# A change to a kernel

A Trainium2 kernel in raw Bass. Each change is traced through the code before it is run; then its result is given, and at the end why.

## The inputs

From the reference program:

~~~python
kernel_name = 'mk_xattn_ffn_d1_seqx_r4_ac5f2b'
~~~

The reference program's inputs, by name, type and shape:

~~~text
x: float32 [128, 128, 256]
ctx_1024: float32 [128, 128, 256]
L0_xattn_Wq: float32 [256, 256]
L0_xattn_bq: float32 [256]
L0_xattn_Wkv: float32 [256, 512]
L0_xattn_bkv: float32 [512]
L0_xattn_Wo: float32 [256, 256]
L0_xattn_bo: float32 [256]
L0_ffn_w_router: float32 [256]
L0_ffn_w_block: float32 [256, 256]
~~~

## The kernel

This version passes the check below. Parts that the changes do not touch are left out, as marked.

~~~python
import math
from contextlib import ExitStack
import concourse.bass as bass
from concourse import mybir
def cross_attention_routed_ffn(
    nc: bass.Bass,
    x: bass.AP,
    ctx_in: bass.AP,
    w_q: bass.AP,
    b_q: bass.AP,
    w_kv: bass.AP,
    b_kv: bass.AP,
    w_o: bass.AP,
    b_o: bass.AP,
    w_router: bass.AP,
    w_block: bass.AP,
    out: bass.AP,
):
    f32 = mybir.dt.float32
    f32r = mybir.dt.float32r
    ALU = mybir.AluOpType
    ACT = mybir.ActivationFunctionType
    AX = mybir.AxisListType
    B, T, E = x.shape
    H = 16
    D = E // H
    P = 128
    C = E // P
    J = 4
    KEEP = int(T * 0.75)
    DROP = T - KEEP
    EPS = 1e-5
    LOWEST = -3.4028234663852886e38
    SCALE = 1.0 / D ** 0.5
    assert T == P and E == C * P and B % 16 == 0 and DROP % 8 == 0
    GROUP = 8
    R = 16
    CUBIC = 0.044715
    SLOPE = (2.0 / math.pi) ** 0.5
    ZW = E + 2
    TINY = 2.0 ** -126
    ctx = ExitStack()
    with ctx:
        def sb(name, shape, dt=f32):
            return ctx.enter_context(nc.sbuf_tensor(name, shape, dt))
        def sem(name):
            return ctx.enter_context(nc.semaphore(name))
        x_sb = sb("x_sb", [P, R, E])
        c_sb = sb("c_sb", [P, 8, E])
        xhat = sb("xhat", [P, 4, E])
        t_hi = sb("t_hi", [P, 4, 2, C, 2 * T], f32r)
        t_lo = sb("t_lo", [P, 4, 2, C, 2 * T], f32r)
        q_raw = sb("q_raw", [P, 2, C, 2, T])
        q_eo = sb("q_eo", [P, 2, 2, C, 2, T])
        k_sb = sb("k_sb", [P, 2, C, 2 * T])
        v_sb = sb("v_sb", [P, 2, E])
        v_pad = sb("v_pad", [P, 2, H // 2, 3, D])
        e_sb = sb("e_sb", [P, 4, J, C, 2, T])
        o_sb = sb("o_sb", [P, 2, E])
        x1_sb = sb("x1_sb", [P, R, E])
        xt_hi = sb("xt_hi", [P, 2, E], f32r)
        xt_lo = sb("xt_lo", [P, 2, E], f32r)
        z_sb = sb("z_sb", [P, R, ZW])
        g_sb = sb("g_sb", [P, 4, E])
        w_hi = {n: sb(f"w_{n}_hi", [P, C, E], f32r) for n in "qkv"}
        w_lo = {n: sb(f"w_{n}_lo", [P, C, E], f32r) for n in "qkv"}
        w_o_sb = sb("w_o_sb", [P, C, E])
        w_z_sb = sb("w_z_sb", [P, C, ZW])
        w_z_hi = sb("w_z_hi", [P, C, ZW], f32r)
        w_z_lo = sb("w_z_lo", [P, C, ZW], f32r)
        bq_sb = sb("bq_sb", [P, C])
        bk_sb = sb("bk_sb", [P, C])
        bv_sb = sb("bv_sb", [P, E])
        bo_sb = sb("bo_sb", [P, E])
        ident = sb("ident", [P, P])
        minus_mean = sb("minus_mean", [P, P])
        minus_half = sb("minus_half", [P, 2])
        head_mask = sb("head_mask", [P, 2])
        bq_even_odd = sb("bq_even_odd", [P, 2, C])
        st1 = sb("st1", [P, R // 2, 6])
        neg_m1 = sb("neg_m1", [P, R])
        ve1 = sb("ve1", [P, R])
        rstd1 = sb("rstd1", [P, R])
        st2 = sb("st2", [P, R // 2, 6])
        st2_one = sb("st2_one", [P, 2, 6])
        ve2 = sb("ve2", [P, R])
        rstd2 = sb("rstd2", [P, R])
        neg_max = sb("neg_max", [P, 4, H])
        sums = sb("sums", [P, 4, C, 2, 2])
        recip = sb("recip", [P, 4, H])
        cand = sb("cand", [GROUP, T])
        top8 = sb("top8", [GROUP, 8])
        keep_row = sb("keep_row", [P, T])
        half_keep = sb("half_keep", [P, 2, GROUP])
        drop_rstd = sb("drop_rstd", [P, 2, GROUP])
        alpha = sb("alpha", [P, 2, GROUP])
        beta = sb("beta", [P, 2, GROUP])
        index_after = sb("index_after", [P, T])
        is_lower = sb("is_lower", [P, 4, T])
        lower = sb("lower", [P, R])
        last_half_keep = sb("last_half_keep", [P, R])
        last_drop_rstd = sb("last_drop_rstd", [P, R])
        last_alpha = sb("last_alpha", [P, R])
        last_beta = sb("last_beta", [P, R])
        count_mean_m2 = "p g (q k) -> p (g q) k"
        mean1 = st1[:, :, :].rearrange(count_mean_m2, q=2)[:, :, 1]
        m2_1 = st1[:, :, :].rearrange(count_mean_m2, q=2)[:, :, 2]
        mean2 = st2[:, :, :].rearrange(count_mean_m2, q=2)[:, :, 1]
        m2_2 = st2[:, :, :].rearrange(count_mean_m2, q=2)[:, :, 2]
        mean_var_one = st2[:, :, :].rearrange(count_mean_m2, q=2)[:, :, 1:3]
        raw = z_sb[:, :, :].rearrange("p b e -> p (b e)")
        raw_w, at = {}, 0
        for n in "qkv":
            raw_w[n] = raw[:, at:at + C * E].rearrange("p (c e) -> p c e", c=C)
            at += C * E
        ps_s = ctx.enter_context(nc.psum_tensor("ps_s", [P, J + 1, C, 2, T], f32))
        ps_t = ctx.enter_context(nc.psum_tensor("ps_t", [P, 512], f32))
        ps_a = ctx.enter_context(nc.psum_tensor("ps_a", [P, 512], f32))
        ps_q = ctx.enter_context(nc.psum_tensor("ps_q", [P, 512], f32))
        ps_attn, ps_v, ps_proj = ps_a[:, 0:E], ps_a[:, E:2 * E], ps_a[:, E:2 * E]
        ps_xt = ps_q[:, 0:E]
        ps_z = ps_t[:, 0:ZW]
        ps_fifth = ps_s[:, J, :, :, :].rearrange("p c q t -> p (c q t)")
        ps_cand, ps_keep, ps_mean = ps_fifth[0:GROUP, 0:T], ps_fifth[:, T:2 * T], ps_a[:, 0:ZW]
        def bank(b, j):
            return J if j == 0 and b % 2 == 1 else j
        def score_bank(j):
            return ps_s[:, j, :, :, :].rearrange("p c q t -> p (c q t)")
        RANKED = B - R
        RANKS_OF_SLOT = {B - 5: (B - 16, B - 15), B - 4: (B - 14, B - 13), B - 3: (B - 12, B - 11, B - 10),
                         B - 2: (B - 9, B - 8), B - 1: (B - 7, B - 6)}
        def ranked_through(s):
            return sum(len(v) for n, v in RANKS_OF_SLOT.items() if n <= s)
        def rank_tile(b):
            for s, batches in RANKS_OF_SLOT.items():
                if b in batches:
                    k = batches.index(b)
                    return score_bank(bank(s - 1, 0))[:, k * T:(k + 1) * T]
            return score_bank(J if b == B - 2 else 0)[:, 0:T]
        def attention_tile(b):
            return score_bank({B - 2: 1, B - 1: J}[b])[:, 0:E] if b >= B - 2 else ps_attn
        def projection_tile(b):
            return {B - 3: ps_q[:, 0:E], B - 1: score_bank(1)[:, 0:E]}.get(b, ps_proj)
        def x1_tile(b):
            return score_bank(3)[:, 0:E] if b in (B - 3, B - 1) else ps_xt
        def product_tile(b):
            return score_bank(2)[:, 0:ZW] if b in (B - 4, B - 2) else ps_z
        def finals_of_slot(s):
            if s <= B - 6:
                return (s - R,)
            return tuple(b for b in (B - 21 + 2 * (s - B + 5), B - 20 + 2 * (s - B + 5)))
        def inputs_bank(b):
            return ps_a if b in (1, 3) else ps_t
        def keys_bank(b):
            return ps_fifth if b == 0 else ps_q
        def stripes(b):
            return (b // 4 + b // 2 % 2) * 128
        def has(b):
            return 0 <= b < B
        def upto(b):
            return min(b + 1, B)
        def pair(b):
            return b % R // 2
        def landed(b):
            return b // R * 16 + 16
        x_in = [sem(f"x_in{i}") for i in range(8)]
        c_in = [sem(f"c_in{i}") for i in range(8)]
        stored = [sem(f"stored{i}") for i in range(8)]
        w_in = {n: sem(f"w_{n}_in") for n in "qkvoz"}
        qk_bias_in, vo_bias_in = sem("qk_bias_in"), sem("vo_bias_in")
        const_ready = sem("const_ready")
        mask_step = sem("mask_step")
        v_pad_zero = sem("v_pad_zero")
        bq_scaled, head_mask_ready, bq_even_odd_ready = sem("bq_scaled"), sem("head_mask_r"), sem("bq_eo_r")
        w_hi_ready = {n: sem(f"w_{n}_hi_ready") for n in "qkv"}
        w_lo_ready = {n: sem(f"w_{n}_lo_ready") for n in "qkv"}
        w_mean_mm, w_z_ready = sem("w_mean_mm"), sem("w_z_ready")
        w_z_hi_ready, w_z_lo_ready = sem("w_z_hi_ready"), sem("w_z_lo_ready")
        st1_ready, ve1_ready, rstd1_ready = sem("st1_r"), sem("ve1_r"), sem("rstd1_r")
        st2_ready, ve2_ready, rstd2_ready = sem("st2_r"), sem("ve2_r"), sem("rstd2_r")
        st2_one_ready, mean_var_one_ready = sem("st2_one_r"), sem("mean_var_one_r")
        xhat_ready = sem("xhat_ready")
        xb_ready = sem("xb_ready")
        t_mm = sem("t_mm")
        t_hi_ready = sem("t_hi_ready")
        t_lo_ready = sem("t_lo_ready")
        q_mm = sem("q_mm")
        q_raw_ready = sem("q_raw_ready")
        q_eo_zero = sem("q_eo_zero")
        q_eo_in = [sem(f"q_eo_in{i}") for i in range(2)]
        k_mm = sem("k_mm")
        k_ready = sem("k_ready")
        s_mm = [sem(f"s_mm{j}") for j in range(J)]
        max_ready = [sem(f"max_ready{j}") for j in range(J)]
        exp_ready = [sem(f"exp_ready{j}") for j in range(J)]
        recip_ready, recip_23_ready = sem("recip_ready"), sem("recip_23_ready")
        v_mm = sem("v_mm")
        v_ready = sem("v_ready")
        v_pad_ready = sem("v_pad_ready")
        a_mm = sem("a_mm")
        o_ready = sem("o_ready")
        o_mm = sem("o_mm")
        x1_ready = sem("x1_ready")
        xt_mm = sem("xt_mm")
        xt_hi_ready = sem("xt_hi_ready")
        xt_ready = sem("xt_ready")
        z_mm = sem("z_mm")
        z_ready = sem("z_ready")
        square_ready = sem("square_ready")
        factor_ready = sem("factor_ready")
        cubic_ready = sem("cubic_ready")
        tanh_ready = sem("tanh_ready")
        gelu_ready, gelu_sum_ready = sem("gelu_ready"), sem("gelu_sum_ready")
        score_mm = sem("score_mm")
        cand_ready = sem("cand_ready")
        top_found = sem("top_found")
        top_dropped = sem("top_dropped")
        keep_row_ready = sem("keep_row_ready")
        keep_mm = sem("keep_mm")
        keep_col_ready = sem("keep_col_ready")
        beta_ready = sem("beta_ready")
        u_ready, u_act_ready = sem("u_ready"), sem("u_act_ready")
        square_act_ready, gelu_dve_ready = sem("square_act_ready"), sem("gelu_dve_ready")
        final_ready = sem("final_ready")
        index_step, index_after_ready = sem("index_step"), sem("index_after_ready")
        z_act_ready = sem("z_act_ready")
        rank_mm, rank_ready = sem("rank_mm"), sem("rank_ready")
        last_drop_ready, last_beta_ready = sem("last_drop_ready"), sem("last_beta_ready")
        block = ctx.enter_context(nc.Block())
        U_ON_ACT = tuple(range(B - 9, B))
        SQUARE_ON_ACT, GELU_ON_DVE, PRODUCT_ON_ACT = B - 5, B - 6, B - 4
        def u_on_act(b):
            return sum(1 for n in U_ON_ACT if n <= b)
        @block.sync
        def _(sp):
            def load_x(b):
                if b % 2 == 0 and has(b):
                    if has(b - R):
                        sp.wait_ge(x1_ready, upto(b + 1 - R))
                    sp.dma_start(x_sb[:, b % R:b % R + 2, :],
                                 x[b:b + 2, :, :].rearrange("b t e -> t b e")).then_inc(x_in[pair(b)], 16)
            def load_c(b):
                if b % 2 == 0 and has(b):
                    if has(b - 8):
                        sp.wait_ge(t_mm, upto(b - 7))
                    sp.dma_start(c_sb[:, b % 8:b % 8 + 2, :],
                                 ctx_in[b:b + 2, :, :].rearrange("b t e -> t b e")).then_inc(c_in[pair(b)], 16)
            def store(b):
                if b % 2 == 0 and has(b):
                    sp.wait_ge(final_ready, upto(b + 1))
                    sp.dma_start(out[b:b + 2, :, :].rearrange("b t e -> t b e"),
                                 z_sb[:, b % R:b % R + 2, 0:E]).then_inc(stored[pair(b)], 16)
            def queries_even_odd(b):
                if b % 2 == 0 and b >= 2 and has(b):
                    n = (b // 2) % 2
                    if b == 2:
                        sp.wait_ge(q_eo_zero, 1)
                    sp.wait_ge(q_raw_ready, upto(b + 1))
                    if has(b - 4):
                        sp.wait_ge(s_mm[J - 1], upto(b - 3))
                    for par in range(2):
                        for j in range(J):
                            rows = slice(32 * j + D * par, 32 * j + D * par + D)
                            sp.dma_start(q_eo[rows, n, par, :, :, :], q_raw[rows, n, :, :, :]).then_inc(q_eo_in[n], 16)
            load_x(0)
            load_c(0)
            load_x(2)
            load_c(2)
            load_x(4)
            load_c(4)
            load_x(6)
            sp.dma_start(w_z_sb[:, :, 0:E], w_block.rearrange("(c p) e -> p c e", p=P)).then_inc(w_in["z"], 16)
            with nc.allow_non_contiguous_dma(reason="a vector of 256 elements, once"):
                sp.dma_start(w_z_sb[:, :, E:E + 1], w_router.rearrange("(c p a) -> p c a", p=P, a=1)).then_inc(w_in["z"], 16)
            sp.dma_start(bv_sb[:, :], b_kv[E:2 * E].rearrange("(a e) -> a e", a=1).to_broadcast([P, E])).then_inc(vo_bias_in, 16)
            sp.dma_start(bo_sb[:, :], b_o.rearrange("(a e) -> a e", a=1).to_broadcast([P, E])).then_inc(vo_bias_in, 16)
# ... lines 277 to 290 left out
        def _(pe):
            pe.wait_ge(const_ready, 1)
            def turn_identity(times):
                for n in range(times):
                    nc.tensor.transpose(ps_s[:, 0, 0, n % 2, :], ident[:, :], ident[:, :])
            turn_identity(24)
            def three_terms(dst, lhs, rhs):
                terms = [(a, b) for a, b in ((0, 0), (1, 0), (0, 1))]
                for c in range(C):
                    for n, (a, b) in enumerate(terms):
                        last = nc.tensor.matmul(dst, lhs(a, c), rhs(b, c), start=(c == 0 and n == 0),
                                                stop=(c == C - 1 and n == len(terms) - 1))
                return last
            def full_terms(dst, lhs, rhs):
                for c in range(C):
                    last = nc.tensor.matmul(dst, lhs(c), rhs(c), start=(c == 0), stop=(c == C - 1))
                return last
            def mean_of_block_weights():
                pe.wait_ge(w_in["z"], 32)
                pe.wait_ge(t_lo_ready, upto(3))
                full_terms(ps_mean, lambda c: minus_mean[:, :], lambda c: w_z_sb[:, c, :]).then_inc(w_mean_mm, 1)
            def pair_ready(b, settled=False):
                if b % 2 == 0 and has(b):
                    if b == 0:
                        pe.wait_ge(q_raw_ready, upto(b + 1))
                    else:
                        pe.wait_ge(q_eo_in[(b // 2) % 2], stripes(b))
                    if not settled:
                        pe.wait_ge(k_ready, upto(b + 1))
            def inputs_ready(b):
                if has(b):
                    pe.wait_ge(xhat_ready, upto(b))
                    if b % 2 == 0:
                        pe.wait_ge(c_in[pair(b)], landed(b))
# ... lines 325 to 342 left out
            def router_bank_free(b):
                if b % GROUP == 5 and has(b - 13) and b - 13 < RANKED:
                    pe.wait_ge(cand_ready, upto(b - 13 + 7))
                if b % GROUP == 1 and has(b - 17):
                    pe.wait_ge(keep_col_ready, upto(b - 17 + 7))
# ... lines 348 to 397 left out
            def rank_columns_of_slot(s):
                if s in RANKS_OF_SLOT:
                    pe.wait_ge(exp_ready[0], upto(s - 1))
                    for b in RANKS_OF_SLOT[s]:
                        rank_columns(b)
            def scaled_values_ready(b):
                pe.wait_ge(v_pad_ready, upto(b))
# ... lines 405 to 490 left out
            def candidates(b):
                if b % GROUP == 0 and has(b) and b < RANKED:
                    pe.wait_ge(z_ready, upto(b + 7))
                    pe.wait_ge(exp_ready[0], upto(b + 11))
                    r = b % R
                    nc.tensor.transpose(ps_cand, z_sb[:, r:r + GROUP, E], ident[:, :]).then_inc(score_mm, 8)
            def keep_columns(b):
                if b % GROUP == 0 and has(b) and b < RANKED:
                    pe.wait_ge(keep_row_ready, upto(b + 7))
                    pe.wait_ge(exp_ready[0], upto(b + 15))
                    nc.tensor.transpose(ps_keep, keep_row[:, :], ident[:, :]).then_inc(keep_mm, 8)
# ... lines 502 to 520 left out
            for s in range(2, B - 1):
                sure = 20 <= s < B - 8
                scores(s)
                transpose_inputs(s + 5, s > 2)
                values(s - 1)
                queries_or_keys(s + 2, 1, sure)
                queries_or_keys(s + 3, 0, sure)
                keep_columns(s - 16)
                candidates(s - 12)
                rank_columns_of_slot(s)
                projection(s - 2, sure)
                pair_ready(s + 1, sure)
                inputs_ready(s + 6)
                block_product(s - 4, sure)
                if sure:
                    scaled_values_ready(s - 1)
                transpose_x1(s - 3, sure)
                router_bank_free(s + 1)
                attention(s - 1, sure)
            scores(B - 1)
            values(B - 2)
# ... lines 542 to 563 left out
        def _(act):
            def weights_high(n):
                act.wait_ge(w_in[n], 16)
                nc.scalar.activation(w_hi[n][:, :, :], raw_w[n], ACT.Copy,
                                     scale=SCALE if n == "q" else 1.0).then_inc(w_hi_ready[n], 1)
            def block_weights_high():
                act.wait_ge(w_z_ready, 1)
                nc.scalar.copy(w_z_hi[:, :, :], w_z_sb[:, :, :]).then_inc(w_z_hi_ready, 1)
            def x1_high(b, settled=False):
                if has(b):
                    act.wait_ge(xt_mm, upto(b))
                    nc.scalar.copy(xt_hi[:, b % 2, :], x1_tile(b)).then_inc(xt_hi_ready, 1)
# ... lines 576 to 591 left out
            def inputs_high(b, settled=False):
                if has(b):
                    act.wait_ge(t_mm, upto(b))
                    if has(b - 8) and not settled:
                        act.wait_ge(v_mm, upto(b - 8))
                    n, h = (b // 2) % 4, b % 2
                    nc.scalar.copy(t_hi[:, n, :, :, h * T:(h + 1) * T].rearrange("p k c t -> p (k c) t"),
                                   inputs_bank(b)[:, :].rearrange("p (n t) -> p n t", t=T)).then_inc(t_hi_ready, 1)
            def attention_copy(b, settled=False):
                if has(b):
                    act.wait_ge(a_mm, upto(b))
                    if has(b - 2) and not settled:
                        act.wait_ge(o_mm, upto(b - 2))
                    nc.scalar.copy(o_sb[:, b % 2, :], attention_tile(b)).then_inc(o_ready, 1)
            def gelu_square(b):
# ... lines 607 to 614 left out
                nc.scalar.activation(g_sb[:, b % 4, :], z_sb[:, b % R, 0:E], ACT.Square).then_inc(square_act_ready, 1)
            def unprocessed(b):
                n, r = b - RANKED, b % R
                act.wait_ge(last_beta_ready, n + 1)
                act.wait_ge(xt_mm, upto(b))
                nc.scalar.activation(x1_sb[:, r, :], x1_sb[:, r, :], ACT.Identity, bias=last_beta[:, n:n + 1],
                                     scale=last_alpha[:, n:n + 1]).then_inc(u_act_ready, 1)
            def product_scaled(b):
                act.wait_ge(z_mm, upto(b))
                act.wait_ge(rstd2_ready, upto(b))
                if b % 2 == 0:
                    act.wait_ge(stored[pair(b)], landed(b - R))
                nc.scalar.activation(z_sb[:, b % R, :], product_tile(b), ACT.Copy,
                                     scale=rstd2[:, b % R:b % R + 1]).then_inc(z_act_ready, 1)
            def gelu_tanh(b):
                if has(b):
                    act.wait_ge(cubic_ready, upto(b))
                    nc.scalar.activation(g_sb[:, b % 4, :], g_sb[:, b % 4, :], ACT.Tanh, scale=SLOPE).then_inc(tanh_ready, 1)
# ... lines 633 to 665 left out
            for s in range(2, B):
                sure = 20 <= s < B - 1
                x1_high(s - 4, sure)
                exps(s - 1, 0, halves=(0,))
                attention_copy(s - 2, sure)
                exps(s - 1, 0, halves=(1,))
                gelu_tanh(s - 7)
                inputs_high(s + 5, sure)
                exps(s, 3, sure)
                exps(s, 2)
                exps(s, 1)
# ... lines 677 to 684 left out
            gelu_tanh(B - 6)
            product_scaled(B - 4)
            attention_copy(B - 1)
            gelu_square(B - 4)
            unprocessed(B - 9)
            unprocessed(B - 8)
            gelu_tanh(B - 5)
            unprocessed(B - 7)
            unprocessed(B - 6)
            product_scaled(B - 3)
            x1_high(B - 2)
            x1_high(B - 1)
            gelu_square(B - 3)
            gelu_tanh(B - 4)
            product_scaled(B - 2)
            gelu_square(B - 2)
            unprocessed(B - 5)
            product_scaled(B - 1)
            gelu_square(B - 1)
            gelu_tanh(B - 3)
            unprocessed(B - 4)
            gelu_tanh(B - 2)
            unprocessed(B - 3)
            unprocessed(B - 2)
            gelu_tanh(B - 1)
            unprocessed(B - 1)
        @block.vector
        def _(dve):
            def even_odd_mask():
                dve.wait_ge(const_ready, 1)
                nc.vector.tensor_reduce(head_mask[:, :], ident[:, :].rearrange("p (g q d) -> p q g d", q=2, d=D), AX.XY,
                                        ALU.add).then_inc(head_mask_ready, 1)
# ... lines 717 to 724 left out
            def weights_low(n):
                dve.wait_ge(w_hi_ready[n], 1)
                nc.vector.scalar_tensor_tensor(w_lo[n][:, :, :], raw_w[n], SCALE if n == "q" else 1.0,
                                               w_hi[n][:, :, :].bitcast(f32), ALU.mult,
                                               ALU.subtract).then_inc(w_lo_ready[n], 1)
            def centre_block_weights():
                dve.wait_ge(w_mean_mm, 1)
                for c in range(C):
                    last = nc.vector.tensor_tensor(w_z_sb[:, c, :], w_z_sb[:, c, :], ps_mean, ALU.add)
                last.then_inc(w_z_ready, 1)
            def maxima(b, j):
                if not has(b):
                    return
                dve.wait_ge(s_mm[j], upto(b))
                nc.vector.tensor_reduce(neg_max[:, b % 4, :].rearrange("p (c j q) -> p j c q", c=C, j=J)[:, j, :, :],
                                        ps_s[:, bank(b, j), :, :, :], AX.X, ALU.max, negate=True).then_inc(max_ready[j], 1)
            def block_weights_low():
                dve.wait_ge(w_z_hi_ready, 1)
                nc.vector.tensor_tensor(w_z_lo[:, :, :], w_z_sb[:, :, :], w_z_hi[:, :, :].bitcast(f32),
                                        ALU.subtract).then_inc(w_z_lo_ready, 1)
            def x1_low(b):
                if has(b):
                    dve.wait_ge(xt_hi_ready, upto(b))
                    nc.vector.tensor_tensor(xt_lo[:, b % 2, :], x1_tile(b), xt_hi[:, b % 2, :].bitcast(f32),
                                            ALU.subtract).then_inc(xt_ready, 1)
            def residual(b, settled=False):
                if has(b):
                    dve.wait_ge(o_mm, upto(b))
                    if not settled:
                        dve.wait_ge(xb_ready, upto(b))
                    nc.vector.tensor_tensor(x1_sb[:, b % R, :], projection_tile(b), x_sb[:, b % R, :],
                                            ALU.add).then_inc(x1_ready, 1)
            def stats2_of_pair(b):
                if b % 2 == 0 and has(b):
                    dve.wait_ge(x1_ready, upto(b + 1))
                    nc.vector.bn_stats(st2[:, pair(b), :],
                                       x1_sb[:, b % R:b % R + 2, :].rearrange("p q e -> p e q")).then_inc(st2_ready, 2)
            def stats2_of_one(b):
                dve.wait_ge(x1_ready, upto(b))
                nc.vector.bn_stats(st2_one[:, b % 2, :], x1_sb[:, b % R, :]).then_inc(st2_one_ready, 1)
            def aggregate2_of_one(b):
                dve.wait_ge(st2_one_ready, b - (B - 2) + 1)
                nc.vector.bn_aggr(mean_var_one[:, b % R, :], st2_one[:, b % 2, :]).then_inc(mean_var_one_ready, 1)
            def stats1_of_pair(b):
                if b % 2 == 0 and has(b):
                    dve.wait_ge(x_in[pair(b)], landed(b))
                    nc.vector.bn_stats(st1[:, pair(b), :],
                                       x_sb[:, b % R:b % R + 2, :].rearrange("p q e -> p e q")).then_inc(st1_ready, 2)
            def inverse_sums_23(b):
                if has(b):
                    dve.wait_ge(exp_ready[2], upto(b))
                    nc.vector.reciprocal(recip[:, b % 4, :].rearrange("p (c j q) -> p j c q", c=C, j=J)[:, 2:4, :, :],
                                         ps_s[:, 2:4, :, :, 0]).then_inc(recip_23_ready, 1)
            def inverse_sums_01(b):
                if has(b):
                    dve.wait_ge(exp_ready[0], upto(b))
                    nc.vector.reciprocal(recip[:, b % 4, :].rearrange("p (c j q) -> p c j q", c=C, j=J)[:, :, 0:2, :],
                                         sums[:, b % 4, :, :, :]).then_inc(recip_ready, 1)
            def inputs_low(b):
                if has(b):
                    n, h = (b // 2) % 4, b % 2
                    dve.wait_ge(t_hi_ready, upto(b))
                    part = (slice(None), n, slice(None), slice(None), slice(h * T, (h + 1) * T))
                    nc.vector.tensor_tensor(t_lo[part].rearrange("p k c t -> p (k c) t"),
                                            inputs_bank(b)[:, :].rearrange("p (n t) -> p n t", t=T),
                                            t_hi[part].rearrange("p k c t -> p (k c) t").bitcast(f32),
                                            ALU.subtract).then_inc(t_lo_ready, 1)
            def queries(b, settled=False):
                if b % 2 == 0 and has(b):
                    dve.wait_ge(q_mm, upto(b + 1))
                    if has(b - 6) and not settled:
                        dve.wait_ge(q_eo_in[(b // 2) % 2], stripes(b - 4))
                    if b == 2:
                        dve.wait_ge(bq_scaled, 1)
                    nc.vector.tensor_tensor(q_raw[:, (b // 2) % 2, :, :, :].rearrange("p c b t -> p c (b t)"),
                                            ps_q[:, :].rearrange("p (c t) -> p c t", c=C),
                                            bq_sb[:, :].rearrange("p (c a) -> p c a", a=1).to_broadcast([P, C, 2 * T]),
                                            ALU.add).then_inc(q_raw_ready, 2)
            def keys(b, settled=False):
                if b % 2 == 0 and has(b):
                    dve.wait_ge(k_mm, upto(b + 1))
                    if has(b - 4) and not settled:
                        dve.wait_ge(s_mm[J - 1], upto(b - 3))
                    if b == 0:
                        dve.wait_ge(qk_bias_in, 32)
                    nc.vector.tensor_tensor(k_sb[:, (b // 2) % 2, :, :],
                                            keys_bank(b)[:, :].rearrange("p (c t) -> p c t", c=C),
                                            bk_sb[:, :].rearrange("p (c a) -> p c a", a=1).to_broadcast([P, C, 2 * T]),
                                            ALU.add).then_inc(k_ready, 2)
            def values_and_bias(b, settled=False):
                if has(b):
                    dve.wait_ge(v_mm, upto(b))
                    if b == 0:
                        dve.wait_ge(vo_bias_in, 32)
                    if has(b - 2) and not settled:
                        dve.wait_ge(v_pad_ready, upto(b - 2))
                    nc.vector.tensor_tensor(v_sb[:, b % 2, :], ps_v, bv_sb[:, :], ALU.add).then_inc(v_ready, 1)
            def product_scaled(b, settled=False):
                if has(b):
                    dve.wait_ge(z_mm, upto(b))
                    if not settled:
                        dve.wait_ge(rstd2_ready, upto(b))
                    if b % 2 == 0 and has(b - R):
                        dve.wait_ge(stored[pair(b)], landed(b - R))
                    if b == 0:
                        dve.wait_ge(w_lo_ready["v"], 1)
                    nc.vector.tensor_scalar(z_sb[:, b % R, :], ps_z, rstd2[:, b % R:b % R + 1], None,
                                            ALU.mult).then_inc(z_ready, 1)
            def gelu_product(b):
                dve.wait_ge(tanh_ready, upto(b))
                nc.vector.scalar_tensor_tensor(z_sb[:, b % R, 0:E], g_sb[:, b % 4, :], 1.0, z_sb[:, b % R, 0:E],
                                               ALU.add, ALU.mult).then_inc(gelu_dve_ready, 1)
            def router(b, step):
                if b % GROUP or not has(b) or b >= RANKED:
                    return
                if step == 0:
                    dve.wait_ge(score_mm, upto(b + 7))
                    nc.vector.tensor_scalar(cand[:, :], ps_cand[:, ::-1], -1.0, None, ALU.mult).then_inc(cand_ready, 8)
                elif step <= 8:
                    rnd, replace = divmod(step - 1, 2)
                    if replace:
                        dve.wait_ge(top_found, b + 2 * rnd + 2)
                        nc.vector.match_replace(cand[:, :], top8[:, :], cand[:, :], LOWEST).then_inc(top_dropped, 2)
                    else:
                        if rnd == 0:
                            dve.wait_ge(cand_ready, b + 8)
                        else:
                            dve.wait_ge(top_dropped, b + 2 * rnd)
                        nc.vector.max(top8[:, :], cand[:, :]).then_inc(top_found, 2)
                elif step == 9:
                    dve.wait_ge(top_dropped, b + 8)
                    if has(b - 1):
                        dve.wait_ge(keep_mm, b)
                    nc.vector.tensor_scalar(keep_row[0:GROUP, ::-1], cand[:, :], LOWEST, None, ALU.is_gt).then_inc(keep_row_ready, 8)
                elif step == 10:
                    dve.wait_ge(keep_mm, b + 8)
                    dve.wait_ge(rstd2_ready, b + 8)
                    g, r = (b // GROUP) % 2, b % R
                    nc.vector.scalar_tensor_tensor(drop_rstd[:, g, :], ps_keep[:, 0:GROUP], -1.0, rstd2[:, r:r + GROUP], ALU.add, ALU.mult)
                    nc.vector.tensor_scalar(half_keep[:, g, :], ps_keep[:, 0:GROUP], 0.5, None, ALU.mult).then_inc(keep_col_ready, 8)
            def final(b, settled=False):
                if has(b):
                    if b in U_ON_ACT:
                        dve.wait_ge(u_act_ready, u_on_act(b))
                    else:
                        dve.wait_ge(u_ready, b + 1 - u_on_act(b))
                    if settled:
                        pass
                    elif b < GELU_ON_DVE:
                        dve.wait_ge(gelu_ready, upto(b))
                    else:
                        dve.wait_ge(gelu_dve_ready, b - GELU_ON_DVE + 1)
                    k, r, n = b % GROUP, b % R, b - RANKED
                    factor = half_keep[:, (b // GROUP) % 2, k:k + 1] if n < 0 else last_half_keep[:, n:n + 1]
                    nc.vector.scalar_tensor_tensor(z_sb[:, r, 0:E], z_sb[:, r, 0:E], factor,
                                                   x1_sb[:, r, :], ALU.mult, ALU.add).then_inc(final_ready, 1)
            def rank(b, through=None):
                n, r = b - RANKED, b % R
                dve.wait_ge(rank_mm, through or n + 1)
                if b == RANKED:
                    dve.wait_ge(index_after_ready, 1)
                if n >= 4:
                    dve.wait_ge(rank_ready, n - 3)
                nc.vector.scalar_tensor_tensor(is_lower[:, n % 4, :], rank_tile(b), z_sb[:, r, E:E + 1], index_after[:, :],
                                               ALU.subtract, ALU.is_lt, accum_out=lower[:, n:n + 1]).then_inc(rank_ready, 1)
            def ranks_of_slot(s):
                for b in RANKS_OF_SLOT.get(s, ()):
                    rank(b, ranked_through(s))
            def last_kept(b, count=1):
                n, r = b - RANKED, b % R
                dve.wait_ge(rank_ready, n + count)
                nc.vector.tensor_scalar(last_half_keep[:, n:n + count], lower[:, n:n + count], DROP - 0.5, 0.5,
                                        ALU.is_ge, ALU.mult)
                nc.vector.scalar_tensor_tensor(last_drop_rstd[:, n:n + count], lower[:, n:n + count], DROP - 0.5,
                                               rstd2[:, r:r + count], ALU.is_lt, ALU.mult).then_inc(last_drop_ready, count)
            def last_scale_and_shift(b, count=1):
                n, r = b - RANKED, b % R
                dve.wait_ge(last_drop_ready, n + count)
                nc.vector.scalar_tensor_tensor(last_beta[:, n:n + count], last_drop_rstd[:, n:n + count], -1.0,
                                               mean2[:, r:r + count], ALU.mult, ALU.mult)
                nc.vector.tensor_scalar(last_alpha[:, n:n + count], last_drop_rstd[:, n:n + count], 1.0, None,
                                        ALU.add).then_inc(last_beta_ready, count)
            def kept_of_slot(s):
                if s in RANKS_OF_SLOT:
                    last_kept(RANKS_OF_SLOT[s][0], len(RANKS_OF_SLOT[s]))
            def scale_and_shift_of_slot(s):
                if s in RANKS_OF_SLOT:
                    last_scale_and_shift(RANKS_OF_SLOT[s][0], len(RANKS_OF_SLOT[s]))
            even_odd_mask()
            stats1_of_pair(0)
            weights_low("q")
            stats1_of_pair(2)
            weights_low("k")
            inputs_low(0)
            inputs_low(1)
            query_bias()
            stats1_of_pair(4)
            inputs_low(2)
            nc.vector.memset(v_pad[:, :, :, :, :], 0.0).then_inc(v_pad_zero, 1)
            keys(0)
            inputs_low(3)
            for j in (3, 2, 1, 0):
                maxima(0, j)
            queries(2)
            weights_low("v")
            inputs_low(4)
            inverse_sums_23(0)
            keys(2)
            stats1_of_pair(6)
            maxima(1, 3)
            maxima(1, 2)
            centre_block_weights()
            inverse_sums_01(0)
            maxima(1, 1)
            inputs_low(5)
            values_and_bias(0)
            maxima(1, 0)
            inputs_low(6)
            inverse_sums_23(1)
            stats1_of_pair(8)
            queries(4)
            for s in range(2, B - 1):
                sure = 20 <= s < B - 1
                x1_low(s - 4)
                if s == 3:
                    block_weights_low()
                router(s - 13, 2)
                router(s - 14, 4)
                router(s - 15, 6)
                router(s - 16, 8)
                maxima(s, 3)
                maxima(s, 2)
                router(s - 16, 9)
                values_and_bias(s - 1, sure)
                inputs_low(s + 5)
                inverse_sums_01(s - 1)
                maxima(s, 1)
                queries(s + 3, sure)
                router(s - 16, 10)
                router(s - 12, 0)
                keys(s + 2, sure)
                residual(s - 2, sure)
                maxima(s, 0)
                ranks_of_slot(s)
                router(s - 12, 1)
                router(s - 13, 3)
                router(s - 14, 5)
                router(s - 15, 7)
                inverse_sums_23(s)
                kept_of_slot(s)
                for b in finals_of_slot(s):
                    final(b, sure and s <= B - 6)
                stats2_of_pair(s - 3)
                scale_and_shift_of_slot(s)
                if s >= 4:
                    stats1_of_pair(s + 10)
                product_scaled(s - 4, sure)
                if s < 4:
                    stats1_of_pair(2 * s + 6)
            x1_low(B - 5)
            maxima(B - 1, 3)
            maxima(B - 1, 2)
            values_and_bias(B - 2)
            inverse_sums_01(B - 2)
            maxima(B - 1, 1)
            residual(B - 3)
            maxima(B - 1, 0)
            ranks_of_slot(B - 1)
            values_and_bias(B - 1)
            inverse_sums_23(B - 1)
            x1_low(B - 4)
            product_scaled(B - 5)
            kept_of_slot(B - 1)
            inverse_sums_01(B - 1)
            scale_and_shift_of_slot(B - 1)
            stats2_of_pair(B - 4)
            x1_low(B - 3)
            for b in range(B - 13, B - 9):
                final(b)
            gelu_product(B - 6)
            rank(B - 5)
            residual(B - 2)
            last_kept(B - 5)
            stats2_of_one(B - 2)
            last_scale_and_shift(B - 5)
            aggregate2_of_one(B - 2)
            final(B - 9)
            residual(B - 1)
            stats2_of_one(B - 1)
            final(B - 8)
            aggregate2_of_one(B - 1)
            rank(B - 4)
            x1_low(B - 2)
            last_kept(B - 4)
            x1_low(B - 1)
            last_scale_and_shift(B - 4)
            final(B - 7)
            gelu_product(B - 5)
            final(B - 6)
            rank(B - 3)
            gelu_product(B - 4)
            last_kept(B - 3)
            final(B - 5)
            last_scale_and_shift(B - 3)
            rank(B - 2)
            gelu_product(B - 3)
            last_kept(B - 2)
            final(B - 4)
            last_scale_and_shift(B - 2)
            rank(B - 1)
            gelu_product(B - 2)
            last_kept(B - 1)
            final(B - 3)
            last_scale_and_shift(B - 1)
            final(B - 2)
            gelu_product(B - 1)
            final(B - 1)
        @block.gpsimd
        def _(pool):
            nc.gpsimd.memset(ident[:, :], 0.0).then_inc(mask_step, 1)
            nc.gpsimd.memset(keep_row[:, :], 0.0).then_inc(mask_step, 1)
            nc.gpsimd.memset(minus_half[:, :], -0.5).then_inc(mask_step, 1)
            nc.gpsimd.memset(w_z_sb[:, :, E + 1:E + 2], 0.0).then_inc(mask_step, 1)
            nc.gpsimd.memset(minus_mean[:, :], -1.0 / E).then_inc(mask_step, 1)
            pool.wait_ge(mask_step, 5)
            nc.gpsimd.affine_select(out=ident[:, :], in_=ident[:, :], compare_op=ALU.not_equal, fill=1.0, base=0,
                                    pattern=[[-1, P]], channel_multiplier=1).then_inc(const_ready, 1)
            nc.gpsimd.memset(q_eo[:, 1, :, :, :, :], 0.0).then_inc(q_eo_zero, 1)
            def mark_later_tokens():
                nc.gpsimd.memset(index_after[:, :], 0.0).then_inc(index_step, 1)
                pool.wait_ge(index_step, 1)
                nc.gpsimd.affine_select(out=index_after[:, :], in_=index_after[:, :], compare_op=ALU.is_ge, fill=TINY, base=0,
                                        pattern=[[-1, P]], channel_multiplier=1).then_inc(index_after_ready, 1)
            def rstd1_of_pair(b):
                if b % 2 == 0 and has(b):
                    r = slice(b % R, b % R + 2)
                    pool.wait_ge(st1_ready, upto(b + 1))
                    nc.gpsimd.tensor_scalar(ve1[:, r], m2_1[:, r], 1.0 / E, EPS, ALU.mult, ALU.add).then_inc(ve1_ready, 2)
                    nc.gpsimd.tensor_scalar(neg_m1[:, r], mean1[:, r], -1.0, None, ALU.mult)
                    pool.wait_ge(ve1_ready, upto(b + 1))
                    nc.gpsimd.tensor_tensor(rstd1[:, r], ve1[:, r], minus_half[:, :], ALU.pow).then_inc(rstd1_ready, 2)
            def normalise(b, settled=False):
                if has(b):
                    r = b % R
                    pool.wait_ge(rstd1_ready, upto(b))
                    if has(b - 4) and not settled:
                        pool.wait_ge(t_mm, upto(b - 4))
                    nc.gpsimd.tensor_scalar(xhat[:, b % 4, :], x_sb[:, r, :], neg_m1[:, r:r + 1], rstd1[:, r:r + 1],
                                            ALU.add, ALU.mult).then_inc(xhat_ready, 1)
            def input_and_bias(b):
                if has(b):
                    pool.wait_ge(xhat_ready, upto(b))
                    if b == 0:
                        pool.wait_ge(vo_bias_in, 32)
                    nc.gpsimd.tensor_tensor(x_sb[:, b % R, :], x_sb[:, b % R, :], bo_sb[:, :],
                                            ALU.add).then_inc(xb_ready, 1)
            def values_over_sums(b, settled=False):
                if has(b):
                    pool.wait_ge(recip_ready, upto(b))
                    if not settled:
                        pool.wait_ge(v_ready, upto(b))
                    if has(b - 2) and not settled:
                        pool.wait_ge(a_mm, upto(b - 2))
                    nc.gpsimd.tensor_tensor(v_pad[:, b % 2, :, 0:3:2, :],
                                            v_sb[:, b % 2, :].rearrange("p (g q d) -> p g q d", q=2, d=D),
                                            recip[:, b % 4, :].rearrange("p (g q a) -> p g q a", q=2, a=1)
                                            .to_broadcast([P, H // 2, 2, D]),
                                            ALU.mult).then_inc(v_pad_ready, 1)
            def rstd2_of_pair(b):
                if b % 2 == 0 and has(b):
                    r = slice(b % R, b % R + 2)
                    pool.wait_ge(st2_ready, upto(b + 1))
                    nc.gpsimd.tensor_scalar(ve2[:, r], m2_2[:, r], 1.0 / E, EPS, ALU.mult, ALU.add).then_inc(ve2_ready, 2)
                    pool.wait_ge(ve2_ready, upto(b + 1))
                    nc.gpsimd.tensor_tensor(rstd2[:, r], ve2[:, r], minus_half[:, :], ALU.pow).then_inc(rstd2_ready, 2)
            def rstd2_of_one(b):
                pool.wait_ge(mean_var_one_ready, b - (B - 2) + 1)
                nc.gpsimd.tensor_scalar(ve2[:, b % R:b % R + 1], m2_2[:, b % R:b % R + 1], 1.0, EPS,
                                        ALU.mult, ALU.add).then_inc(ve2_ready, 1)
                pool.wait_ge(ve2_ready, upto(b))
                nc.gpsimd.tensor_tensor(rstd2[:, b % R:b % R + 1], ve2[:, b % R:b % R + 1], minus_half[:, 0:1],
                                        ALU.pow).then_inc(rstd2_ready, 1)
            def gelu_square(b, settled=False):
                if has(b):
                    pool.wait_ge(z_ready, upto(b))
                    if has(b - 4) and not settled:
                        pool.wait_ge(gelu_ready, upto(b - 4))
                    nc.gpsimd.tensor_tensor(g_sb[:, b % 4, :], z_sb[:, b % R, 0:E], z_sb[:, b % R, 0:E],
                                            ALU.mult).then_inc(square_ready, 1)
            def gelu_factor(b):
                if has(b):
                    if b < SQUARE_ON_ACT:
                        pool.wait_ge(square_ready, upto(b))
                    else:
                        pool.wait_ge(square_act_ready, b - SQUARE_ON_ACT + 1)
                    nc.gpsimd.tensor_scalar(g_sb[:, b % 4, :], g_sb[:, b % 4, :], CUBIC, 1.0,
                                            ALU.mult, ALU.add).then_inc(factor_ready, 1)
            def gelu_cubic(b):
                if has(b):
                    pool.wait_ge(factor_ready, upto(b))
                    nc.gpsimd.tensor_tensor(g_sb[:, b % 4, :], g_sb[:, b % 4, :], z_sb[:, b % R, 0:E],
                                            ALU.mult).then_inc(cubic_ready, 1)
            def gelu_sum(b):
                if has(b):
                    pool.wait_ge(tanh_ready, upto(b))
                    nc.gpsimd.tensor_scalar(g_sb[:, b % 4, :], g_sb[:, b % 4, :], 1.0, 1.0,
                                            ALU.add, ALU.mult).then_inc(gelu_sum_ready, 1)
            def gelu_product(b):
                if has(b):
                    pool.wait_ge(gelu_sum_ready, upto(b))
                    nc.gpsimd.tensor_tensor(z_sb[:, b % R, 0:E], g_sb[:, b % 4, :], z_sb[:, b % R, 0:E],
                                            ALU.mult).then_inc(gelu_ready, 1)
            def scale_and_shift(b):
                if b % GROUP == 0 and has(b) and b < RANKED:
                    g, r = (b // GROUP) % 2, b % R
                    pool.wait_ge(keep_col_ready, upto(b + 7))
                    nc.gpsimd.tensor_tensor(beta[:, g, :], drop_rstd[:, g, :], mean2[:, r:r + GROUP], ALU.mult)
                    nc.gpsimd.tensor_scalar(alpha[:, g, :], drop_rstd[:, g, :], -1.0, 1.0, ALU.mult, ALU.add).then_inc(beta_ready, 8)
            def unprocessed(b, settled=False):
                if has(b):
                    g, k, r, n = (b // GROUP) % 2, b % GROUP, b % R, b - RANKED
                    if n < 0:
                        pool.wait_ge(beta_ready, upto(b))
                        scale, shift = alpha[:, g, k:k + 1], beta[:, g, k:k + 1]
                    else:
                        pool.wait_ge(last_beta_ready, n + 1)
                        scale, shift = last_alpha[:, n:n + 1], last_beta[:, n:n + 1]
                    if not settled:
                        pool.wait_ge(xt_mm, upto(b))
                    nc.gpsimd.tensor_scalar(x1_sb[:, r, :], x1_sb[:, r, :], scale, shift,
                                            ALU.mult, ALU.add).then_inc(u_ready, 1)
            rstd1_of_pair(0)
            normalise(0)
            normalise(1)
            rstd1_of_pair(2)
            normalise(2)
            normalise(3)
            rstd1_of_pair(4)
            normalise(4)
            normalise(5)
            input_and_bias(0)
            input_and_bias(1)
            rstd1_of_pair(6)
            normalise(6)
            normalise(7)
            input_and_bias(2)
            input_and_bias(3)
            pool.wait_ge(v_pad_zero, 1)
            values_over_sums(0)
            rstd1_of_pair(8)
            for s in range(2, 4):
                values_over_sums(s - 1)
                normalise(s + 6)
                input_and_bias(2 * s)
                input_and_bias(2 * s + 1)
                rstd1_of_pair(2 * s + 6)
            normalise(10)
            for s in range(4, B):
                sure = 20 <= s < B - 1
                normalise(s + 7, sure)
                rstd1_of_pair(s + 9)
                rstd2_of_pair(s - 4)
                gelu_square(s - 5, sure)
                values_over_sums(s - 1, sure)
                scale_and_shift(s - 16)
                if s == B - 20:
                    mark_later_tokens()
                for b in finals_of_slot(s):
                    unprocessed(b, sure and s <= B - 6)
                gelu_factor(s - 5)
                gelu_sum(s - 7)
                input_and_bias(s + 4)
                gelu_cubic(s - 5)
                gelu_product(s - 7)
            unprocessed(B - 11)
            unprocessed(B - 10)
            values_over_sums(B - 1)
            rstd2_of_pair(B - 4)
            gelu_sum(B - 7)
            gelu_product(B - 7)
            gelu_factor(B - 5)
            gelu_cubic(B - 5)
            rstd2_of_one(B - 2)
            gelu_factor(B - 4)
            gelu_cubic(B - 4)
            rstd2_of_one(B - 1)
            gelu_factor(B - 3)
            gelu_cubic(B - 3)
            gelu_factor(B - 2)
            gelu_cubic(B - 2)
            gelu_factor(B - 1)
            gelu_cubic(B - 1)
_INS = ["x", "ctx_1024", "L0_xattn_Wq", "L0_xattn_bq", "L0_xattn_Wkv", "L0_xattn_bkv", "L0_xattn_Wo", "L0_xattn_bo",
        "L0_ffn_w_router", "L0_ffn_w_block"]
def kernel(**inputs):
    import numpy as _np
    import concourse.bacc as _bacc
    from concourse import mybir as _mybir
    from concourse.bass_utils import run_bass_kernel_spmd as _run
    nc = _bacc.Bacc("TRN2", target_bir_lowering=False, num_devices=1)
    arrays, args = {}, []
    for name in _INS:
        a = _np.ascontiguousarray(inputs[name])
        arrays[f"in_{name}"] = a
        args.append(nc.dram_tensor(f"in_{name}", a.shape, _mybir.dt.from_np(a.dtype), kind="ExternalInput").ap())
    shape = inputs["x"].shape
    args.append(nc.dram_tensor("out", shape, _mybir.dt.float32, kind="ExternalOutput").ap())
    cross_attention_routed_ffn(nc, *args)
    r = _run(nc, [arrays], core_ids=[0])
    return r.results[0]["out"]
~~~

## The check

Each version is built for the chip and then run in the instruction-level simulator with its race detector on. The run must end, and the outputs must be finite and agree with the reference within bounds. A version can fail by a data race, a semaphore race, a deadlock, NaN or inf, wrong values, a read of memory that it has not written, or a refusal by the build. The simulator fills memory that was never written with NaN and refuses most reads of bytes that still belong to an earlier tile. The race detector takes semaphore waits and drains, with what follows from them, as order. Queue order serves between TensorE's matmuls and transposes, except in the row-tile case below; on another engine it does not order a compute instruction's write after an earlier compute instruction's read, whatever the distance. It also counts as data races, when nothing orders them, two engines on one PSUM bank and 32-partition quadrant, reads included; two matmuls from different row tiles of one tiling mode into one bank and quadrant; and two Pool instructions in which different Q7 cores both read or both write the same 16 partitions, the cores being counted from each operand's start partition. A wait on an engine's compute instruction covers its earlier compute instructions. Most reads of SBUF or PSUM bytes last written under another tensor's name are refused, padding included.

## Change 1, to the kernel above

~~~diff
--- before.py
+++ after.py
@@ -146,9 +146,15 @@
         def product_tile(b):
             return score_bank(2)[:, 0:ZW] if b in (B - 4, B - 2) else ps_z
         def finals_of_slot(s):
+            if s <= B - 5:
+                return (s - R,)
+            return (B - 20 + 2 * (s - B + 4), B - 19 + 2 * (s - B + 4))
+        def unprocessed_of_slot(s):
             if s <= B - 6:
                 return (s - R,)
-            return tuple(b for b in (B - 21 + 2 * (s - B + 5), B - 20 + 2 * (s - B + 5)))
+            if s == B - 5:
+                return (B - 21, B - 20, B - 19)
+            return (B - 18 + 2 * (s - B + 4), B - 17 + 2 * (s - B + 4))
         def inputs_bank(b):
             return ps_a if b in (1, 3) else ps_t
         def keys_bank(b):
@@ -958,24 +964,25 @@
                 values_and_bias(s - 1, sure)
                 inputs_low(s + 5)
                 inverse_sums_01(s - 1)
+                if s >= B - 4:
+                    final(finals_of_slot(s)[0])
                 maxima(s, 1)
                 queries(s + 3, sure)
                 router(s - 16, 10)
                 router(s - 12, 0)
                 keys(s + 2, sure)
+                ranks_of_slot(s)
                 residual(s - 2, sure)
                 maxima(s, 0)
-                ranks_of_slot(s)
                 router(s - 12, 1)
                 router(s - 13, 3)
                 router(s - 14, 5)
                 router(s - 15, 7)
                 inverse_sums_23(s)
                 kept_of_slot(s)
-                for b in finals_of_slot(s):
-                    final(b, sure and s <= B - 6)
+                final(finals_of_slot(s)[-1], sure and s <= B - 6)
+                scale_and_shift_of_slot(s)
                 stats2_of_pair(s - 3)
-                scale_and_shift_of_slot(s)
                 if s >= 4:
                     stats1_of_pair(s + 10)
                 product_scaled(s - 4, sure)
@@ -986,21 +993,24 @@
             maxima(B - 1, 2)
             values_and_bias(B - 2)
             inverse_sums_01(B - 2)
+            final(B - 14)
             maxima(B - 1, 1)
+            ranks_of_slot(B - 1)
             residual(B - 3)
             maxima(B - 1, 0)
-            ranks_of_slot(B - 1)
             values_and_bias(B - 1)
             inverse_sums_23(B - 1)
+            kept_of_slot(B - 1)
+            product_scaled(B - 5)
+            scale_and_shift_of_slot(B - 1)
             x1_low(B - 4)
-            product_scaled(B - 5)
-            kept_of_slot(B - 1)
+            final(B - 13)
+            final(B - 12)
             inverse_sums_01(B - 1)
-            scale_and_shift_of_slot(B - 1)
             stats2_of_pair(B - 4)
             x1_low(B - 3)
-            for b in range(B - 13, B - 9):
-                final(b)
+            final(B - 11)
+            final(B - 10)
             gelu_product(B - 6)
             rank(B - 5)
             residual(B - 2)
@@ -1189,14 +1199,13 @@
                 scale_and_shift(s - 16)
                 if s == B - 20:
                     mark_later_tokens()
-                for b in finals_of_slot(s):
+                for b in unprocessed_of_slot(s):
                     unprocessed(b, sure and s <= B - 6)
                 gelu_factor(s - 5)
                 gelu_sum(s - 7)
                 input_and_bias(s + 4)
                 gelu_cubic(s - 5)
                 gelu_product(s - 7)
-            unprocessed(B - 11)
             unprocessed(B - 10)
             values_over_sums(B - 1)
             rstd2_of_pair(B - 4)
~~~

### Trace

**Step 1. The diff, hunk by hunk.**
- `finals_of_slot`: single until s = B-5, then pairs (B-20,B-19), (B-18,B-17), (B-16,B-15) at s = B-4, B-3, B-2.
- New `unprocessed_of_slot`: B-5 gives (B-21,B-20,B-19), B-4 gives (B-18,B-17), B-3 (B-16,B-15), B-2 (B-14,B-13), B-1 (B-12,B-11). It touches `x1_sb` and `u_ready`.
- Vector loop: an early `final` for s >= B-4, `ranks_of_slot` before `residual` and `maxima(s, 0)`, one late `final`, and `scale_and_shift_of_slot` before `stats2_of_pair`.
- Vector tail: `final(B - 14)` early, ranks earlier, `kept_of_slot(B - 1)` before `product_scaled(B - 5)`, `x1_low(B - 4)` later, the other finals split.
- Pool: the loop uses the new function, and `unprocessed(B - 11)` leaves the tail.

**Step 2. Is every batch processed once and in order?**
Vector: the loop ends at s = B-2, so finals run to B-22 (s = B-6), then B-21, B-20/-19, B-18/-17, B-16/-15. The tail runs B-14, B-13, B-12, B-11, B-10, then B-9 onward as before. Below B-4, `finals_of_slot(s)[-1]` is the only element.
Pool: B-22, then B-21..B-19, B-18/-17, B-16/-15, B-14/-13, B-12/-11, then `unprocessed(B - 10)`. Both sequences are complete and increasing, so the `u_ready` counts fit.

**Step 3. Can the earlier finals deadlock?**
At Vector slot B-4 the early `final(B-20)` waits on `u_ready` from Pool slot B-5. There Pool has passed `rstd2_of_pair(B-9)` (odd, nothing), `gelu_square(B-10)`, whose `z_ready` comes from Vector slot B-6, and `values_over_sums(B-6)`, whose `recip_ready` comes from Vector slot B-5. All are earlier on Vector.
For B-16 at slot B-2, Pool slot B-3 needs `last_beta_ready` >= 1, which Vector slot B-5 gives. For B-14 in the tail, Pool slot B-2 needs 3, given by Vector slot B-4. No cycle appears in the printed lines.

**Step 4. Does moving `ranks_of_slot` disturb a bank?**
`rank` still waits `rank_mm` >= `ranked_through(s)`. The tile lies in bank(s-1, 0), while `maxima(s, 0)` reads bank(s, 0), the other one. PE writes the rank columns after `pe.wait_ge(exp_ready[0], upto(s - 1))`. Its lines that reuse the bank are partly left out, but the read only moves earlier on Vector, so a wait that covered it still covers it.

**Step 5. In the tail, what orders the `rstd2` read of `kept_of_slot(B - 1)`?**
`last_kept(B-7, 2)` reads `rstd2` for B-7 and B-6 and waits only on `rank_ready`. It used to follow `product_scaled(B - 5)`, which waits `rstd2_ready` >= B-4 there; now it precedes it. Pool writes B-6 in `rstd2_of_pair(B-6)` at slot B-2, before `unprocessed(B-14)` in that slot. `final(B - 14)` comes before the ranks and waits `u_ready` >= B-13, which covers the earlier Pool work. This read is ordered.

**Step 6. What orders the `rstd2` read of `product_scaled` in the loop?**
The wait is conditional: `if not settled: dve.wait_ge(rstd2_ready, upto(b))`. The call is `product_scaled(s - 4, sure)` with `sure = 20 <= s < B - 1`, so at s = B-4, B-3 and B-2 it is skipped (for B large enough that these slots reach 20). Some other wait must carry the order.
In a middle slot Pool does `rstd2_of_pair(s-4)` and later in the same slot `unprocessed(s-16)`. Vector's `final(s-16)` in slot s waits for that `u_ready`, then `product_scaled(s-4)` runs. That wait is the cover.
Before the change, slot B-4 had finals B-19 and B-18, both processed in Pool slot B-4, so the cover held there too.

**Step 7. The same place after the change, s = B-4.**
`product_scaled(B-8, True)` reads `rstd2[:, (B-8)%16]`. Pool writes that element in `rstd2_of_pair(B-8)` at Pool slot B-4, since B-8 is even; Pool slot B-5 calls it with B-9 and does nothing.
Vector slot B-4 waits for the `u_ready` of B-20 and B-19. Both now come from Pool slot B-5, before the write. The next `u_ready`, for B-18, comes after the write, but Vector waits for it only in slot B-3. The old cover is gone.

**Step 8. Does any other wait before that read reach Pool slot B-4?**
- `final(B-19)` also waits `gelu_ready` for B-19, produced at Pool slot B-12.
- `values_and_bias`, `keys` and `residual` are settled: only `v_mm`, `k_mm` and `o_mm` remain.
- `router(B-20, 9)` and `router(B-20, 10)` return because B-20 is no multiple of 8; `router(B-16, 0)` returns because B-16 is RANKED. No `rstd2_ready` wait comes from there.
- `z_mm` for B-8: PE issues `block_product(s - 4, sure)` before `attention(s - 1, sure)`. The last values needed by an earlier attention are v_pad of B-6, from Pool slot B-5. v_pad of B-5 is Pool slot B-4 work, but is needed only by the attention after this product.
- `inverse_sums_01(B-5)` waits on ScalarE; `gelu_tanh(B-11)` there waits for cubic B-11, made at Pool slot B-6.
- `stored[pair(B-8)]` follows `final_ready` for B-23, long past.
- `last_kept` waits only on Vector's own `rank_ready`.

Parts of block_product, attention, exps and projection are left out and are not guessed at; the printed data flow of those stages does not consume `rstd2` of B-8. Nothing shown orders the read after Pool's write.

**Step 9. Is it repeated?**
At s = B-3, `product_scaled(B-7)` reads the other half of that pair, and `final(B-17)` waits for Pool slot B-4: ordered. At s = B-2, `product_scaled(B-6)` needs `rstd2_of_pair(B-6)` from Pool slot B-2, but the finals B-16 and B-15 come from Pool slot B-3: uncovered again.
The tail's `product_scaled(B - 5)` has its own wait.

**Step 10. The other `rstd2` and `x1_sb` reads.**
`last_kept` at B-2 reads B-9 and B-8; the early `final(B-16)` covers Pool slot B-3, later than the B-8 write. At B-3 it reads up to B-10, covered by slot B-4. `x1_low(B - 4)` still waits `xt_hi_ready`, and `z_mm` for B-5 precedes that transpose on PE in the loop pattern, so the swap makes no cycle.

**Step 11. Weighing.**
The Trainium skill's architecture overview states that engines run in parallel and that unsynchronised access to the same memory is a hazard. Vector reads `rstd2` of B-8 while Pool's write of it has no path to that read; the lost path was the same-slot `u_ready`. If Pool lags, the stale scale of B-24 would give wrong values, but the race detector does not depend on timing. The forecast is a data race on `rstd2`, first at slot B-4.

Verdict before the run: it fails with a data race (chance of passing: 7 in 100).

### Result

The version failed with a data race.

~~~text
RaceCondition: Single-core race (core 0)
READ(rstd2) without proper synchronization with prior op WRITE(rstd2) which is Pool instruction #1436, but this READ is only synchronized with Pool instructions through #1429.
Prior Instruction I-20906 :  PL TensorTensor out=[dt.float32@rstd2_set+8:[[16, 128], [1, 2]]] in=[dt.float32@ve2_set+8:[[16, 128], [1, 2]], dt.float32@minus_half_set:[[2, 128], [1, 2]]] op=AluOpType.pow  update:S[rstd2_r]+=2
Current Instruction I-17799 : DVE TensorScalarPtr wait:S[stored4]>=112 out=[dt.float32@z_sb_set+2064:[[4128, 128], [1, 258]]] in=[dt.float32@ps_t_set:[[512, 128], [1, 258]], dt.float32@rstd2_set+8:[[16, 128], [1, 1]]] op0=AluOpType.mult reverse0=False op1=AluOpType.bypass reverse1=False apply_transpose=False is_tensor_scalar_addr=False is_scalar_tensor_tensor=False is_tensor_tensor_scan=False negate_second_output=False  update:S[z_ready]++1
~~~

## Trying a fix

Steps 6 to 9 found this. The message's `rstd2_set+8` is column 8, batch B-8: Pool's `pow` #1436 writes it, while Vector's `product_scaled` is synchronized only through #1429. The settled call skips `rstd2_ready` at slots B-4 and B-2, so both need that wait restored.

~~~diff
--- before.py
+++ after.py
@@ -986,5 +986,5 @@
                 if s >= 4:
                     stats1_of_pair(s + 10)
-                product_scaled(s - 4, sure)
+                product_scaled(s - 4, sure and s < B - 4)
                 if s < 4:
                     stats1_of_pair(2 * s + 6)
~~~

From slot B-4 the scale is read only after `rstd2_ready` reaches `upto(b)`. Pool needs only statistics from Vector's previous slot for those pairs, so no cycle appears. Slot B-5 reads B-9, written in Pool slot B-6 and covered by `final(B-21)`. Pool's reuse of `g_sb` stays ordered by its own `ve2_ready` waits. Settled `values_and_bias` calls keep enough cover from earlier finals. The remaining risk is a second lost order in left-out tail lines. Chance of passing: 87 in 100.

The patched version passed the check.

The run confirms that the direct wait removes the race and that no second fault shows in the simulator; the patched version was not run on a chip. It is a cure and keeps every part of the change. At slots B-4 and B-2 it makes the product wait for Pool's `rstd2` write, which the read needs; at B-3 `final(B-17)` already gave the order. The try says "restored", but this wait was skipped there before the change too.

## Why change 1 failed

The rule comes from the code: a read whose own wait is skipped by `settled` needs another wait that reaches its producer. Before the change, Vector's finals in slots B-4 and B-2 waited for `u_ready` increments that Pool made in the same slot, after `rstd2_of_pair`.

A chip would be exposed too: the Trainium skill's architecture overview says engines run in parallel and unsynchronised access to the same memory is a real hazard.

The trace in hindsight. Steps 6 to 8 decided it, and they hold. Recounted with B = 128, which `stored4` >= 112 and a `z_sb` offset of 8 × 258 give, they name batch 120, at `rstd2` offset 8.

Step 9's second uncovered read, `product_scaled(B-6)` at slot B-2, follows from the same lines. The message does not name it, and the patched version has a direct wait there. No run tested that slot alone.

Step 8's `z_mm` path, step 4's bank reuse and step 10's order of `z_mm` before the transpose rest partly on left-out PE lines. The message settles the first for B-8. The patched version keeps the moved ranks and `x1_low(B - 4)`, so its pass shows that neither move is a fault in the simulator; it does not show the left-out PE lines themselves.

To carry over. When work whose semaphore another engine waits on moves to an earlier slot, list every read or write whose own wait is skipped by a `settled` flag, and check in each edge slot that the remaining waits still reach the instruction that it must follow.
